# Weights, biases and conditions laid out on the host; the on-chip transpose prologue removed and the small loads moved to the Activation queue

A Trainium2 kernel in raw Bass, reviewed for correctness before it was run.

## The reference

~~~python
import numpy as np
import jax
import jax.numpy as jnp
def _softmax(x, axis=-1):
    return jax.nn.softmax(x, axis=axis)
def _gelu(x):
    return jax.nn.gelu(x, approximate=True)
def _silu(x):
    return jax.nn.silu(x)
def _sigmoid(x):
    return jax.nn.sigmoid(x)
def _layernorm(x, axis=-1, eps=1e-05):
    m = jnp.mean(x, axis=axis, keepdims=True)
    v = jnp.var(x, axis=axis, keepdims=True)
    return (x - m) / jnp.sqrt(v + eps)
def _scatter_add(tgt, idx, src, axis=0):
    return tgt.at[idx].add(src)
def _segment_sum(src, seg, n):
    return jax.ops.segment_sum(src, seg, n)
kernel_name = 'mk_cond_resid_d2_seqx_r2_2fd003'
def setup_inputs(seed: int=0):
    np.random.seed(seed)
    _w = jnp.asarray
    def _rec_inputs():
        import jax
        import jax.numpy as jnp
        _rk = jax.random.key(seed)
        x = -7.109e-05 + 0.9999 * jax.random.normal(jax.random.fold_in(_rk, 1), (128, 128, 2048), jnp.float32)
        _lenS = 128 - jax.random.randint(jax.random.fold_in(_rk, 7), (128,), 0, max(1, 128 // 4) + 1, jnp.int32)
        _lenS2 = 128 - jax.random.randint(jax.random.fold_in(_rk, 8), (128,), 0, max(1, 128 // 4) + 1, jnp.int32)
        itok_B_0_15 = jax.random.randint(jax.random.fold_in(_rk, 11), (128,), 0, 16, jnp.int32)
        itok_B_0_31 = jax.random.randint(jax.random.fold_in(_rk, 12), (128,), 0, 32, jnp.int32)
        return (x, itok_B_0_15, itok_B_0_31)
    x, itok_B_0_15, itok_B_0_31 = _rec_inputs()
    def _L0_cond_setup():
        import jax, jax.numpy as jnp
        import numpy as np
        NUM_CONDITIONS = 16
        IN_CH = 128
        OUT_CH = 128
        B = 64
        T = 2048
        key = jax.random.key(seed)
        k_x, k_w, k_c = jax.random.split(key, 3)
        x = jax.random.normal(k_x, (B, IN_CH, T), dtype=jnp.float32)
        bound = float(np.sqrt(6.0 / IN_CH))
        weights = jax.random.uniform(k_w, (NUM_CONDITIONS, IN_CH, OUT_CH), dtype=jnp.float32, minval=-bound, maxval=bound)
        condition = jax.random.randint(k_c, (B,), 0, NUM_CONDITIONS, dtype=jnp.int64)
        return {'x': x, 'weights': weights, 'condition': condition}
    _L0_cond_all = _L0_cond_setup()
    _L0_cond_in = {k: v for k, v in _L0_cond_all.items() if k in ('weights',)}
    del _L0_cond_all
    def _L1_cond_setup():
        import jax, jax.numpy as jnp
        import numpy as np
        S, C, D = (32, 128, 128)
        B, T = (64, 2048)
        key = jax.random.key(seed)
        k_x, k_w, k_s = jax.random.split(key, 3)
        x = jax.random.normal(k_x, (B, C, T), dtype=jnp.float32)
        subjects = jax.random.randint(k_s, (B,), 0, S, dtype=jnp.int64)
        std = float(np.sqrt(2.0 / (C + D)))
        weights = jax.random.normal(k_w, (S, C, D), dtype=jnp.float32) * std * (1.0 / np.sqrt(C))
        biases = jnp.zeros((S, 1, D), dtype=jnp.float32)
        return {'x': x, 'subjects': subjects, 'weights': weights, 'biases': biases}
    _L1_cond_all = _L1_cond_setup()
    _L1_cond_in = {k: v for k, v in _L1_cond_all.items() if k in ('weights', 'biases')}
    del _L1_cond_all
    return {'x': x, 'itok_B_0_15': itok_B_0_15, 'itok_B_0_31': itok_B_0_31, 'L0_cond_weights': _L0_cond_in['weights'], 'L1_cond_weights': _L1_cond_in['weights'], 'L1_cond_biases': _L1_cond_in['biases']}
def reference(x, itok_B_0_15, itok_B_0_31, L0_cond_weights, L1_cond_weights, L1_cond_biases):
    import jax
    import jax.numpy as jnp
    def _L0_cond_ref(x, weights, condition):
        import jax, jax.numpy as jnp
        import numpy as np
        NUM_CONDITIONS = 16
        IN_CH = 128
        OUT_CH = 128
        B = 64
        T = 2048
        W = weights[condition]
        return jnp.einsum('bct,bcd->bdt', x, W)
    def _L1_cond_ref(x, subjects, weights, biases):
        import jax, jax.numpy as jnp
        import numpy as np
        S, C, D = (32, 128, 128)
        B, T = (64, 2048)
        w = weights[subjects]
        b = biases[subjects]
        out = jnp.einsum('bct,bcd->bdt', x, w)
        return out + jnp.transpose(b, (0, 2, 1))
    x = x + _L0_cond_ref(x, L0_cond_weights, itok_B_0_15)
    x = x + _L1_cond_ref(x, itok_B_0_31, L1_cond_weights, L1_cond_biases)
    return x
_drawn_inputs = setup_inputs
def setup_inputs(seed=0):
    import zlib
    import numpy as np
    out = dict(_drawn_inputs(seed))
    spreads = {'L1_cond_biases': (0.0, 0.1)}
    factors = {}
    for name, (base, spread) in spreads.items():
        noise = np.random.default_rng([zlib.crc32(name.encode()), seed]).standard_normal(out[name].shape)
        drawn = base * np.exp(spread * noise) if base else spread * noise
        out[name] = jnp.asarray(drawn.astype(out[name].dtype))
    for name, factor in factors.items():
        out[name] = (out[name] * factor).astype(out[name].dtype)
    return out
~~~

## The kernel before

This version passed the check below.

~~~python
import concourse.bass as bass
from concourse import mybir
from contextlib import ExitStack
def conditioned_residual_kernel(
    nc: bass.Bass,
    x: bass.AP,
    cond0: bass.AP,
    cond1: bass.AP,
    w0: bass.AP,
    w1: bass.AP,
    bias1: bass.AP,
    out: bass.AP,
):
    fp32 = mybir.dt.float32
    ALU = mybir.AluOpType
    ACT = mybir.ActivationFunctionType
    B, C, T = x.shape
    S0, S1 = w0.shape[0], w1.shape[0]
    CHUNK = 512
    NCH = T // CHUNK
    SLOTS = 8
    PAIR = 2
    LOAD = 16
    TPB = CHUNK // C
    x_rows = x.rearrange("b c t -> (b c) t")
    out_rows = out.rearrange("b c t -> (b c) t")
    ctx = ExitStack()
    with ctx:
        def sb(name, shape, dt=fp32):
            return ctx.enter_context(nc.sbuf_tensor(name, shape, dt))
        def pb(name, shape):
            return ctx.enter_context(nc.psum_tensor(name, shape, fp32))
        def sem(name):
            return ctx.enter_context(nc.semaphore(name))
        cond_sb = sb("cond_sb", [1, 2, B], mybir.dt.int32)
        w0_sb = sb("w0_sb", [C, S0, C])
        w0T = sb("w0T", [C, S0 * C])
        w1_sb = sb("w1_sb", [C, S1, C])
        bias_sb = sb("bias_sb", [S1, C])
        biasT = sb("biasT", [C, S1])
        bias_b = sb("bias_b", [C, SLOTS])
        ident = sb("ident", [C, C])
        map0T = sb("map0T", [C, PAIR, C])
        map1 = sb("map1", [C, PAIR, C])
        both = sb("both", [C, PAIR, C])
        xt = sb("xt", [C, SLOTS, T])
        bank = [pb(f"bank{j}", [C, CHUNK]) for j in range(NCH)]
        comb = [pb(f"comb{j}", [C, CHUNK]) for j in range(PAIR)]
        cond_loaded = sem("cond_loaded")
        w0_loaded = sem("w0_loaded")
        w1_loaded = sem("w1_loaded")
        bias_loaded = sem("bias_loaded")
        zeroed = sem("zeroed")
        ident_ready = sem("ident_ready")
        transposed = sem("transposed")
        w0T_ready = sem("w0T_ready")
        biasT_ready = sem("biasT_ready")
        map0_ready = sem("map0_ready")
        map1_ready = sem("map1_ready")
        bias_ready = sem("bias_ready")
        combined = sem("combined")
        both_ready = sem("both_ready")
        product_done = sem("product_done")
        result_ready = [sem(f"result_ready{j}") for j in range(NCH)]
        x_loaded = [sem(f"x_loaded{s}") for s in range(SLOTS)]
        stored = [sem(f"stored{s}") for s in range(SLOTS)]
        def starts(b):
            return isinstance(b, int) and b == 0
        block = ctx.enter_context(nc.Block())
        @block.sync
        def _(sp):
            sp.dma_start(cond_sb[0:1, 0, :], cond0.rearrange("(o b) -> o b", o=1)).then_inc(cond_loaded, LOAD)
            sp.dma_start(cond_sb[0:1, 1, :], cond1.rearrange("(o b) -> o b", o=1)).then_inc(cond_loaded, LOAD)
            sp.dma_start(w0_sb[:, :, :], w0.rearrange("s c d -> c s d")).then_inc(w0_loaded, LOAD)
            sp.dma_start(bias_sb[:, :], bias1.rearrange("s o d -> s (o d)")).then_inc(bias_loaded, LOAD)
            sp.dma_start(w1_sb[:, :, :], w1.rearrange("s c d -> c s d")).then_inc(w1_loaded, LOAD)
            for s in range(SLOTS):
                sp.dma_start(xt[:, s, :], x_rows[s * C:(s + 1) * C, :]).then_inc(x_loaded[s], LOAD)
            with sp.Fori(1, B // SLOTS) as turn:
                for s in range(SLOTS):
                    sp.wait_ge(stored[s], turn * LOAD)
                    sp.dma_start(xt[:, s, :], x_rows[bass.ds(turn * (SLOTS * C) + s * C, C), :]).then_inc(x_loaded[s], LOAD)
        @block.gpsimd
        def _(pool):
            nc.gpsimd.memset(ident[:, :], 0.0).then_inc(zeroed, 1)
            pool.wait_ge(zeroed, 1)
            nc.gpsimd.affine_select(out=ident[:, :], in_=ident[:, :], compare_op=ALU.not_equal, fill=1.0, base=0,
                                    pattern=[[-1, C]], channel_multiplier=1).then_inc(ident_ready, 1)
            pool.wait_ge(ident_ready, 1)
            pool.wait_ge(cond_loaded, 2 * LOAD)
            pool.wait_ge(w0T_ready, S0 // TPB)
            pool.wait_ge(biasT_ready, 1)
            pool.wait_ge(w1_loaded, LOAD)
            def pick(b, s):
                p = s % PAIR
                i0 = nc.values_load(cond_sb[0:1, 0, bass.ds(b, 1)], engines=[mybir.EngineType.Pool], min_val=0, max_val=S0 - 1,
                                    skip_runtime_bounds_check_because="conditions index the maps")
                i1 = nc.values_load(cond_sb[0:1, 1, bass.ds(b, 1)], engines=[mybir.EngineType.Pool], min_val=0, max_val=S1 - 1,
                                    skip_runtime_bounds_check_because="conditions index the maps")
                nc.gpsimd.tensor_tensor(map0T[:, p, :], w0T[:, bass.ds(i0 * C, C)], ident[:, :],
                                        ALU.add).then_inc(map0_ready, 1)
                nc.gpsimd.tensor_tensor(map1[:, p, :], w1_sb[:, bass.ds(i1, 1), :], ident[:, :],
                                        ALU.add).then_inc(map1_ready, 1)
                nc.gpsimd.tensor_copy(bias_b[:, s:s + 1], biasT[:, bass.ds(i1, 1)]).then_inc(bias_ready, 1)
            for s in range(SLOTS):
                if s >= PAIR:
                    pool.wait_ge(combined, s + 1 - PAIR)
                pick(s, s)
            with pool.Fori(1, B // SLOTS) as turn:
                first = turn * SLOTS
                for s in range(SLOTS):
                    pool.wait_ge(combined, first + (s + 1 - PAIR))
                    pick(first + s, s)
        @block.tensor
        def _(pe):
            pe.wait_ge(ident_ready, 1)
            pe.wait_ge(w0_loaded, LOAD)
            for s in range(S0):
                done = nc.tensor.transpose(bank[s // TPB][:, (s % TPB) * C:(s % TPB + 1) * C], w0_sb[:, s, :],
                                           ident[:, :])
                if s % TPB == TPB - 1:
                    done.then_inc(transposed, 1)
            pe.wait_ge(bias_loaded, LOAD)
            nc.tensor.transpose(comb[1][:, 0:S1], bias_sb[:, :], ident[0:S1, 0:S1]).then_inc(transposed, 1)
            def combine(b, p):
                pe.wait_ge(map0_ready, b + 1)
                pe.wait_ge(map1_ready, b + 1)
                nc.tensor.matmul(comb[p][:, 0:C], map0T[:, p, :], map1[:, p, :],
                                 start=True, stop=True).then_inc(combined, 1)
            def product(b, s, turn):
                pe.wait_ge(x_loaded[s], (turn + 1) * LOAD)
                pe.wait_ge(both_ready, b + 1)
                for j in range(NCH):
                    if not starts(b):
                        pe.wait_ge(result_ready[j], b)
                    nc.tensor.matmul(bank[j][:, :], both[:, s % PAIR, :], xt[:, s, j * CHUNK:(j + 1) * CHUNK],
                                     start=True, stop=True).then_inc(product_done, 1)
            pe.wait_ge(w0T_ready, S0 // TPB)
            combine(0, 0)
            pe.wait_ge(biasT_ready, 1)
            def group(turn, last):
                first = turn * SLOTS
                for s in range(SLOTS):
                    if not (last and s == SLOTS - 1):
                        if not starts(first + s):
                            pe.wait_ge(both_ready, first + s)
                        combine(first + s + 1, (s + 1) % PAIR)
                    product(first + s, s, turn)
            group(0, False)
            with pe.Fori(1, B // SLOTS - 1) as turn:
                group(turn, False)
            group(B // SLOTS - 1, True)
        @block.vector
        def _(dve):
            for g in range(S0 // TPB):
                dve.wait_ge(transposed, g + 1)
                nc.vector.tensor_copy(w0T[:, g * CHUNK:(g + 1) * CHUNK], bank[g][:, :]).then_inc(w0T_ready, 1)
            dve.wait_ge(transposed, S0 // TPB + 1)
            nc.vector.tensor_copy(biasT[:, :], comb[1][:, 0:S1]).then_inc(biasT_ready, 1)
            def copy_map(b, p):
                dve.wait_ge(combined, b + 1)
                nc.vector.tensor_copy(both[:, p, :], comb[p][:, 0:C]).then_inc(both_ready, 1)
            copy_map(0, 0)
            def group(turn, last):
                first = turn * SLOTS
                for s in range(SLOTS):
                    b = first + s
                    if not (last and s == SLOTS - 1):
                        if not starts(b):
                            dve.wait_ge(product_done, b * NCH)
                        copy_map(b + 1, (s + 1) % PAIR)
                    dve.wait_ge(bias_ready, b + 1)
                    for j in range(0, NCH, 2):
                        dve.wait_ge(product_done, b * NCH + (j + 1))
                        nc.vector.tensor_scalar(xt[:, s, j * CHUNK:(j + 1) * CHUNK], bank[j][:, :],
                                                bias_b[:, s:s + 1], None, ALU.add).then_inc(result_ready[j], 1)
            group(0, False)
            with dve.Fori(1, B // SLOTS - 1) as turn:
                group(turn, False)
            group(B // SLOTS - 1, True)
        @block.scalar
        def _(act):
            with act.Fori(0, B // SLOTS) as turn:
                first = turn * SLOTS
                for s in range(SLOTS):
                    b = first + s
                    act.wait_ge(bias_ready, b + 1)
                    for j in range(1, NCH, 2):
                        act.wait_ge(product_done, b * NCH + (j + 1))
                        nc.scalar.activation(xt[:, s, j * CHUNK:(j + 1) * CHUNK], bank[j][:, :], ACT.Identity,
                                             bias=bias_b[:, s:s + 1]).then_inc(result_ready[j], 1)
                    for j in range(NCH):
                        act.wait_ge(result_ready[j], b + 1)
                    act.dma_start(out_rows[bass.ds(b * C, C), :], xt[:, s, :]).then_inc(stored[s], LOAD)
            for s in range(SLOTS):
                act.wait_ge(stored[s], LOAD * (B // SLOTS))
_INS = ['x', 'itok_B_0_15', 'itok_B_0_31', 'L0_cond_weights', 'L1_cond_weights', 'L1_cond_biases']
def kernel(**inputs):
    import numpy as _np
    import concourse.bacc as _bacc
    from concourse import mybir as _mybir
    from concourse.bass_utils import run_bass_kernel_spmd as _run
    nc = _bacc.Bacc("TRN2", target_bir_lowering=False, num_devices=1)
    arrays, args = {}, []
    for name in _INS:
        a = _np.ascontiguousarray(inputs[name])
        arrays[f"in_{name}_dram"] = a
        args.append(nc.dram_tensor(f"in_{name}_dram", a.shape, _mybir.dt.from_np(a.dtype), kind="ExternalInput").ap())
    x = arrays["in_x_dram"]
    args.append(nc.dram_tensor("out_0_dram", x.shape, _mybir.dt.from_np(x.dtype), kind="ExternalOutput").ap())
    conditioned_residual_kernel(nc, *args)
    r = _run(nc, [arrays], core_ids=[0])
    return r.results[0]["out_0_dram"]
~~~

## The change

The kernel folds the two conditioned residual layers into one 128×128 map per batch element, (I+W0)(I+W1), and applies it to that element's x in four 512-column products. This version has the host store W0 already transposed as (d, s, c), W1 as (c, s, d), the bias as (d, s), and the two condition vectors as one (1, 2, B) array. Each table then arrives in one plain DMA, and the TensorE transposes, the VectorE evacuations and their three semaphores disappear. The condition and bias loads are issued from the Activation queue, so that they start alongside the weight loads on SP.

~~~diff
--- before.py
+++ after.py
@@ -3,26 +3,24 @@
 from contextlib import ExitStack
 def conditioned_residual_kernel(
     nc: bass.Bass,
     x: bass.AP,
-    cond0: bass.AP,
-    cond1: bass.AP,
-    w0: bass.AP,
+    conds: bass.AP,
+    w0T: bass.AP,
     w1: bass.AP,
     bias1: bass.AP,
     out: bass.AP,
 ):
     fp32 = mybir.dt.float32
     ALU = mybir.AluOpType
     ACT = mybir.ActivationFunctionType
     B, C, T = x.shape
-    S0, S1 = w0.shape[0], w1.shape[0]
+    S0, S1 = w0T.shape[1], w1.shape[1]
     CHUNK = 512
     NCH = T // CHUNK
     SLOTS = 8
     PAIR = 2
     LOAD = 16
-    TPB = CHUNK // C
     x_rows = x.rearrange("b c t -> (b c) t")
     out_rows = out.rearrange("b c t -> (b c) t")
     ctx = ExitStack()
     with ctx:
@@ -32,13 +30,11 @@
             return ctx.enter_context(nc.psum_tensor(name, shape, fp32))
         def sem(name):
             return ctx.enter_context(nc.semaphore(name))
         cond_sb = sb("cond_sb", [1, 2, B], mybir.dt.int32)
-        w0_sb = sb("w0_sb", [C, S0, C])
-        w0T = sb("w0T", [C, S0 * C])
+        w0T_sb = sb("w0T_sb", [C, S0, C])
         w1_sb = sb("w1_sb", [C, S1, C])
-        bias_sb = sb("bias_sb", [S1, C])
-        biasT = sb("biasT", [C, S1])
+        bias_sb = sb("bias_sb", [C, S1])
         bias_b = sb("bias_b", [C, SLOTS])
         ident = sb("ident", [C, C])
         map0T = sb("map0T", [C, PAIR, C])
         map1 = sb("map1", [C, PAIR, C])
@@ -51,11 +47,8 @@
         w1_loaded = sem("w1_loaded")
         bias_loaded = sem("bias_loaded")
         zeroed = sem("zeroed")
         ident_ready = sem("ident_ready")
-        transposed = sem("transposed")
-        w0T_ready = sem("w0T_ready")
-        biasT_ready = sem("biasT_ready")
         map0_ready = sem("map0_ready")
         map1_ready = sem("map1_ready")
         bias_ready = sem("bias_ready")
         combined = sem("combined")
@@ -68,13 +61,10 @@
             return isinstance(b, int) and b == 0
         block = ctx.enter_context(nc.Block())
         @block.sync
         def _(sp):
-            sp.dma_start(cond_sb[0:1, 0, :], cond0.rearrange("(o b) -> o b", o=1)).then_inc(cond_loaded, LOAD)
-            sp.dma_start(cond_sb[0:1, 1, :], cond1.rearrange("(o b) -> o b", o=1)).then_inc(cond_loaded, LOAD)
-            sp.dma_start(w0_sb[:, :, :], w0.rearrange("s c d -> c s d")).then_inc(w0_loaded, LOAD)
-            sp.dma_start(bias_sb[:, :], bias1.rearrange("s o d -> s (o d)")).then_inc(bias_loaded, LOAD)
-            sp.dma_start(w1_sb[:, :, :], w1.rearrange("s c d -> c s d")).then_inc(w1_loaded, LOAD)
+            sp.dma_start(w0T_sb[:, :, :], w0T).then_inc(w0_loaded, LOAD)
+            sp.dma_start(w1_sb[:, :, :], w1).then_inc(w1_loaded, LOAD)
             for s in range(SLOTS):
                 sp.dma_start(xt[:, s, :], x_rows[s * C:(s + 1) * C, :]).then_inc(x_loaded[s], LOAD)
             with sp.Fori(1, B // SLOTS) as turn:
                 for s in range(SLOTS):
@@ -86,23 +76,23 @@
             pool.wait_ge(zeroed, 1)
             nc.gpsimd.affine_select(out=ident[:, :], in_=ident[:, :], compare_op=ALU.not_equal, fill=1.0, base=0,
                                     pattern=[[-1, C]], channel_multiplier=1).then_inc(ident_ready, 1)
             pool.wait_ge(ident_ready, 1)
-            pool.wait_ge(cond_loaded, 2 * LOAD)
-            pool.wait_ge(w0T_ready, S0 // TPB)
-            pool.wait_ge(biasT_ready, 1)
+            pool.wait_ge(cond_loaded, LOAD)
+            pool.wait_ge(bias_loaded, LOAD)
+            pool.wait_ge(w0_loaded, LOAD)
             pool.wait_ge(w1_loaded, LOAD)
             def pick(b, s):
                 p = s % PAIR
                 i0 = nc.values_load(cond_sb[0:1, 0, bass.ds(b, 1)], engines=[mybir.EngineType.Pool], min_val=0, max_val=S0 - 1,
                                     skip_runtime_bounds_check_because="conditions index the maps")
                 i1 = nc.values_load(cond_sb[0:1, 1, bass.ds(b, 1)], engines=[mybir.EngineType.Pool], min_val=0, max_val=S1 - 1,
                                     skip_runtime_bounds_check_because="conditions index the maps")
-                nc.gpsimd.tensor_tensor(map0T[:, p, :], w0T[:, bass.ds(i0 * C, C)], ident[:, :],
+                nc.gpsimd.tensor_tensor(map0T[:, p, :], w0T_sb[:, bass.ds(i0, 1), :], ident[:, :],
                                         ALU.add).then_inc(map0_ready, 1)
                 nc.gpsimd.tensor_tensor(map1[:, p, :], w1_sb[:, bass.ds(i1, 1), :], ident[:, :],
                                         ALU.add).then_inc(map1_ready, 1)
-                nc.gpsimd.tensor_copy(bias_b[:, s:s + 1], biasT[:, bass.ds(i1, 1)]).then_inc(bias_ready, 1)
+                nc.gpsimd.tensor_copy(bias_b[:, s:s + 1], bias_sb[:, bass.ds(i1, 1)]).then_inc(bias_ready, 1)
             for s in range(SLOTS):
                 if s >= PAIR:
                     pool.wait_ge(combined, s + 1 - PAIR)
                 pick(s, s)
@@ -112,17 +102,8 @@
                     pool.wait_ge(combined, first + (s + 1 - PAIR))
                     pick(first + s, s)
         @block.tensor
         def _(pe):
-            pe.wait_ge(ident_ready, 1)
-            pe.wait_ge(w0_loaded, LOAD)
-            for s in range(S0):
-                done = nc.tensor.transpose(bank[s // TPB][:, (s % TPB) * C:(s % TPB + 1) * C], w0_sb[:, s, :],
-                                           ident[:, :])
-                if s % TPB == TPB - 1:
-                    done.then_inc(transposed, 1)
-            pe.wait_ge(bias_loaded, LOAD)
-            nc.tensor.transpose(comb[1][:, 0:S1], bias_sb[:, :], ident[0:S1, 0:S1]).then_inc(transposed, 1)
             def combine(b, p):
                 pe.wait_ge(map0_ready, b + 1)
                 pe.wait_ge(map1_ready, b + 1)
                 nc.tensor.matmul(comb[p][:, 0:C], map0T[:, p, :], map1[:, p, :],
@@ -134,11 +115,9 @@
                     if not starts(b):
                         pe.wait_ge(result_ready[j], b)
                     nc.tensor.matmul(bank[j][:, :], both[:, s % PAIR, :], xt[:, s, j * CHUNK:(j + 1) * CHUNK],
                                      start=True, stop=True).then_inc(product_done, 1)
-            pe.wait_ge(w0T_ready, S0 // TPB)
             combine(0, 0)
-            pe.wait_ge(biasT_ready, 1)
             def group(turn, last):
                 first = turn * SLOTS
                 for s in range(SLOTS):
                     if not (last and s == SLOTS - 1):
@@ -151,13 +130,8 @@
                 group(turn, False)
             group(B // SLOTS - 1, True)
         @block.vector
         def _(dve):
-            for g in range(S0 // TPB):
-                dve.wait_ge(transposed, g + 1)
-                nc.vector.tensor_copy(w0T[:, g * CHUNK:(g + 1) * CHUNK], bank[g][:, :]).then_inc(w0T_ready, 1)
-            dve.wait_ge(transposed, S0 // TPB + 1)
-            nc.vector.tensor_copy(biasT[:, :], comb[1][:, 0:S1]).then_inc(biasT_ready, 1)
             def copy_map(b, p):
                 dve.wait_ge(combined, b + 1)
                 nc.vector.tensor_copy(both[:, p, :], comb[p][:, 0:C]).then_inc(both_ready, 1)
             copy_map(0, 0)
@@ -179,8 +153,10 @@
                 group(turn, False)
             group(B // SLOTS - 1, True)
         @block.scalar
         def _(act):
+            act.dma_start(cond_sb[:, :, :], conds).then_inc(cond_loaded, LOAD)
+            act.dma_start(bias_sb[:, :], bias1).then_inc(bias_loaded, LOAD)
             with act.Fori(0, B // SLOTS) as turn:
                 first = turn * SLOTS
                 for s in range(SLOTS):
                     b = first + s
@@ -193,18 +169,24 @@
                         act.wait_ge(result_ready[j], b + 1)
                     act.dma_start(out_rows[bass.ds(b * C, C), :], xt[:, s, :]).then_inc(stored[s], LOAD)
             for s in range(SLOTS):
                 act.wait_ge(stored[s], LOAD * (B // SLOTS))
-_INS = ['x', 'itok_B_0_15', 'itok_B_0_31', 'L0_cond_weights', 'L1_cond_weights', 'L1_cond_biases']
-def kernel(**inputs):
+def kernel(x, itok_B_0_15, itok_B_0_31, L0_cond_weights, L1_cond_weights, L1_cond_biases):
     import numpy as _np
     import concourse.bacc as _bacc
     from concourse import mybir as _mybir
     from concourse.bass_utils import run_bass_kernel_spmd as _run
+    laid_out = {
+        "x": _np.asarray(x),
+        "conds": _np.stack([_np.asarray(itok_B_0_15), _np.asarray(itok_B_0_31)])[None],
+        "w0T": _np.asarray(L0_cond_weights).transpose(2, 0, 1),
+        "w1": _np.asarray(L1_cond_weights).transpose(1, 0, 2),
+        "bias1": _np.asarray(L1_cond_biases)[:, 0, :].transpose(1, 0),
+    }
     nc = _bacc.Bacc("TRN2", target_bir_lowering=False, num_devices=1)
     arrays, args = {}, []
-    for name in _INS:
-        a = _np.ascontiguousarray(inputs[name])
+    for name, a in laid_out.items():
+        a = _np.ascontiguousarray(a)
         arrays[f"in_{name}_dram"] = a
         args.append(nc.dram_tensor(f"in_{name}_dram", a.shape, _mybir.dt.from_np(a.dtype), kind="ExternalInput").ap())
     x = arrays["in_x_dram"]
     args.append(nc.dram_tensor("out_0_dram", x.shape, _mybir.dt.from_np(x.dtype), kind="ExternalOutput").ap())
~~~

## The check

The check is the build for the chip, then a run in the instruction-level simulator with its race detector on. The run must end, and the outputs must be finite and agree with the reference within bounds. The ways it can end:

A. it passes
B. a data race: two accesses to the same memory (SBUF, PSUM or DRAM) that nothing orders, a PSUM bank conflict among them
C. a semaphore race: a wait that different increments can meet, or an increment or clear that is not ordered with a wait and can change what the wait sees
D. deadlock or hang: instructions wait on each other for ever, whether the build finds the cycle, the simulator stops, or the run times out
E. NaN or inf turns up in an output or on the way
F. wrong values: finite, but they differ from the reference by more than the check allows
G. a read of memory that was never written or still holds another tile's data, or an access out of bounds
H. the build refuses the kernel: no space, an operand or instruction that the hardware rules do not allow, or a check of the builder such as low-precision accumulation
I. the chip stops the program with an error

## The review, before the run

The risk lies in the prologue. Its removed waits may have ordered something besides the transposes, and the host must reproduce the old layouts exactly.

**Host layouts.**
- The old transpose turned `w0_sb[c, s, d]` into `w0T[d, s*C + c]`. Now `.transpose(2, 0, 1)` on (s, c, d) gives (d, s, c), the same content in the same order.
- `w1` was rearranged "s c d -> c s d", and `.transpose(1, 0, 2)` matches it.
- The bias `[:, 0, :].transpose(1, 0)` is (128, 32), which fits `bias_sb` [C, S1].
- `conds` is (1, 2, 128) int32, which fits `cond_sb` [1, 2, B]. Row 0 holds the 0..15 conditions and row 1 the 0..31 conditions, as `pick` reads them.
- `S0 = w0T.shape[1]` is 16 and `S1 = w1.shape[1]` is 32.
- The `laid_out` order matches the kernel's parameters. `ascontiguousarray` runs before each tensor is declared, and `arrays["in_x_dram"]` still exists for the output shape.

**Table loads.** All four tables are read only by Pool, which waits for each: `cond_loaded` LOAD, `bias_loaded` LOAD, `w0_loaded` LOAD, `w1_loaded` LOAD. Each semaphore now has exactly one DMA adding 16, so no partial count can satisfy a wait. `cond_loaded` dropped from two DMAs to one, and its wait dropped from 32 to 16 with it. ACT issues its two DMAs before its loop and before any wait, so Pool cannot be starved.

**Waits removed from PE.**
- `w0T_ready` protected `bank[0..3]` from product(0) while VectorE still read the transposes. No transpose writes those banks now, so the unguarded product(0) is their first access.
- `biasT_ready` protected `comb[1]` before combine(1, 1), which has no `both_ready` wait because `starts(0)` is true. That bank also has no earlier user now.
- PE no longer reads `ident`. Pool does, after its own `ident_ready` wait.

**Steady state, rechecked without the prologue.**
- `map0T`/`map1`: pick(b) waits `combined` ≥ b−1, so combine(b−2), the previous reader of that pair slot, is done.
- `comb[p]`: combine(b+1) waits `both_ready` ≥ b, so the copy of map b−1 has finished. The other pair slot is another bank.
- `both`: copy_map(b+1) waits `product_done` ≥ 4b, so all four products of b−1 are done.
- `bank[j]`: product(b) waits `result_ready[j]` ≥ b, which is the evacuation of b−1. Even banks go to VectorE and odd banks to ScalarE, so the two never share a bank.
- `bias_b` column s: pick(b) rewrites what b−8 used. Its `combined` ≥ b−1 implies PE issued combine(b−2) after product(b−4), which waited for the results of b−5. Both readers of b−8 are therefore finished.
- `xt` slot: SP waits `stored[s]` ≥ 16·turn before each reload. ACT stores only after all four `result_ready[j]` ≥ b+1.

**Counts.** `combined`, `both_ready`, `map0_ready`, `map1_ready` and `bias_ready` each reach 128, `product_done` reaches 512, and each `result_ready[j]` reaches 128. The Fori split is 1+14+1 groups for PE and VectorE, 1+15 for Pool and SP, and 16 for ACT. The largest waits are all met, and the start (pick 0, combine 0, copy 0, product 0) has no cycle.

**Operands and space.** `w0T_sb[:, bass.ds(i0, 1), :]` has the same form as the `w1_sb` operand that already built, and `bias_sb[:, bass.ds(i1, 1)]` matches the old `biasT` form. Indices stay in 0..15 and 0..31. SBUF use falls and six PSUM banks are used. The DMAs have equal shapes on both sides, with contiguous rows of 8 KiB, 16 KiB and 128 bytes per partition, and 1 KiB for `conds`. No name from the removed code (`TPB`, `w0_sb`, `biasT`, `transposed`) is left behind.

**Numerics.** The `combine` and `product` matmuls are the same fp32 operations on the same values as before.

The place that deserves the least trust is the start of PE's stream, where two bank guards vanished. Both guarded only accesses that vanished with them.

A 95%, B 1%, C 0.5%, D 1%, E 0.3%, F 0.8%, G 0.4%, H 0.9%, I 0.1%.

Forecast: A

## The result

The version passed the check.

## Why

The change removes the on-chip transposes and gives the same tables to Pool in a layout made by the host. It holds because each removed wait either belonged to an access that is also gone or, for Pool's table reads, was replaced by a wait on the load itself, and because the new layouts reproduce the old contents.

**W0's orientation.** The old prologue left W0[c, d] at partition d, column s·C + c of `w0T`. The host now makes the same layout with `.transpose(2, 0, 1)`. The combine matmul takes `map0T[:, p, :]` as its stationary operand, so it computes (I+W0)(I+W1). The product matmul uses the transpose of that, which is the reference's two residual steps. The slip to fear is `.transpose(1, 0, 2)` here too. Both forms have shape (128, 16, 128), so nothing in the build would object, and the result would be finite and wrong (not run).

**Condition order and counts.** Row 0 of `conds` holds values 0..15 and row 1 holds 0..31, as `pick` reads them. Swapped rows would send indices up to 31 into a table of 16, with the runtime bounds check skipped (not run). One DMA now loads both rows and adds 16, and the wait became `pool.wait_ge(cond_loaded, LOAD)`. Left at `2 * LOAD`, Pool would wait for 32 on a count that stops at 16, and PE, VectorE and ScalarE would wait behind it (not run).

**Table loads.** PE used to wait for `w0_loaded` and `bias_loaded`; Pool is now the only reader of all four tables. It waits for each before the first `pick`, including `pool.wait_ge(w0_loaded, LOAD)`. Without that line and the `w1_loaded` wait, `map0T` could be built from unwritten SBUF (not run). ScalarE issues the condition and bias loads ahead of its loop. After the loop's first `act.wait_ge(bias_ready, b + 1)` they would have closed a cycle: ScalarE waiting for Pool, and Pool waiting for loads that ScalarE had yet to issue (not run).

**PSUM at the start.** `bank[0]` to `bank[3]` and `comb[1]` have no user before the main sequence, so the first products and `combine(1, 1)` need no guard on those banks. Every matmul has `start=True`, so no leftover accumulation state matters.

**Steady state.** The waits in the loops are unchanged, and the earlier version passed with them. They do not lean on the prologue. For example, `pe.wait_ge(result_ready[j], b)` puts the evacuation of batch b−1 before the overwrite of bank j, and `sp.wait_ge(stored[s], turn * LOAD)` puts the store before the reload.

The pass shows that the whole is consistent. It does not show which single wait is indispensable, and no run with one left out is shown. It also says nothing of how much time the change saves.

## On a chip

The pass leaves open the timing and the fp32 rounding of the matmuls on a chip, for which nothing is shown. The DMA waits rest on firmer ground: each table has its own semaphore and Pool waits for the full 16, which the Trainium skill's page "DMA: Bandwidth & Descriptors" gives as the only count that means all the data has landed.

## The review in hindsight

The forecast was right. The deciding step was to ask of each removed wait which access it had ordered, and to find that access gone or, for Pool's table reads, a load wait in its place. Of PE's two bank guards the review says: "Both guarded only accesses that vanished with them." The axis-by-axis check of the host transposes closed the wrong-values case, and the `cond_loaded` count closed the hang.

One point could have been sharper. The review calls `w0T_ready` and `biasT_ready` on PE the protection of the banks. In the earlier version Pool waited for both before its first `pick`, and `combine(0, 0)` waited for `map0_ready`, so the ordering already reached PE through Pool. The change removes Pool's two waits as well, so the start rests on the transposes being gone and not on that chain. W0's axis order, where a wrong permutation can have the same shape, deserved at least as much distrust as those two lines.

## What to carry to other kernels

When a preparation stage moves from the chip to the host, list every wait that goes with it and name the access it ordered; the wait may go only if that access goes or something else still orders it. Recount each semaphore whose number of DMAs changed, and check that its wait moved to the engine that now reads the data. Write out the axis order of each host transpose, because a square matrix in the wrong orientation keeps its shape.
